# A change to a kernel

A Trainium2 kernel in Tile for eight cores. Each change is traced through the code before it is run; then its result is given, and at the end why.

## The inputs

From the reference program:

~~~python
kernel_name = 'mk_cond_seq_d1_seqx_r2_d9c5c8'
~~~

The reference program's inputs, by name, type and shape, before any split over the cores:

~~~text
x: bfloat16 [2, 2048, 512]
cond_1024: bfloat16 [2, 512]
L0_cond_Wc: bfloat16 [512, 3072]
L0_cond_bc: bfloat16 [3072]
L0_cond_Wq: bfloat16 [512, 512]
L0_cond_bq: bfloat16 [512]
L0_cond_Wk: bfloat16 [512, 512]
L0_cond_bk: bfloat16 [512]
L0_cond_Wv: bfloat16 [512, 512]
L0_cond_bv: bfloat16 [512]
L0_cond_Wo: bfloat16 [512, 512]
L0_cond_bo: bfloat16 [512]
L0_cond_W1: bfloat16 [512, 2048]
L0_cond_b1: bfloat16 [2048]
L0_cond_W2: bfloat16 [2048, 512]
L0_cond_b2: bfloat16 [512]
~~~

## The kernel

This version passes the check below.

~~~python
import contextlib
from concourse import bass, mybir
from concourse.libnrt import (
    TRN2_NUM_CORES_PER_NODE,
    PhysicalAddress,
    get_dma_mask_from_physical,
    logical_to_physical_core_id,
)
from concourse.kernels.custom_comms.operand import DstId, remote_transfer
BF = mybir.dt.bfloat16
F32 = mybir.dt.float32
ALU = mybir.AluOpType
AF = mybir.ActivationFunctionType
ET = mybir.EngineType
NODE = TRN2_NUM_CORES_PER_NODE
GROUPS = [list(range(8))]
S = 2048
H = 512
EPS = 1e-5
LMIN = 1e-26
LMAX = 1e30
BQ = [512, 512, 512, 256, 256]
SL = [0, 1, 2, 3, 3]
RO = [0, 0, 0, 0, 64]
BR = [n // 4 for n in BQ]
NQB = 5
NCH = 4
PLAIN = (0, 1, 2, 3, 4, 5, 8, 12, 13)
PSUM = bass.MemoryType.PSUM
def input_shard_spec():
    return {}
def _phys(arm, rank):
    node_id_4 = arm.node_id_4
    lg = arm.logical % NODE
    return logical_to_physical_core_id(lg - lg % 8 + rank, node_id_4 & 1, trn_type="TRN2")
def _pick(ps, pd, taken, n):
    free = get_dma_mask_from_physical(ps, pd) & ~taken
    mine = [e for e in range(16) if free >> e & 1][:n]
    assert len(mine) == n, (ps, pd, hex(free))
    return sum(1 << e for e in mine)
def kernel(tc, ins, outs):
    nc = tc.nc
    out = outs[0]
    ins = {k: v[(slice(None),) * len(v.shape)] for k, v in ins.items()}
    x = ins["x"].rearrange("b s f -> (b s) f")
    Wc, bc = ins["L0_cond_Wc"], ins["L0_cond_bc"]
    cond = ins["cond_1024"]
    Wq, Wk, Wv, Wo = (ins["L0_cond_W" + n] for n in "qkvo")
    bq, bk, bv, bo = (ins["L0_cond_b" + n] for n in "qkvo")
    W1, b1, W2, b2 = (ins["L0_cond_" + n] for n in ("W1", "b1", "W2", "b2"))
    pid = nc.sync.partition_id()
    bat = nc.sync.snap(pid // 4)
    grp = nc.sync.snap(pid % 4)
    es = contextlib.ExitStack()
    with es:
        es_r = es.enter_context(contextlib.ExitStack())
        es_m = contextlib.ExitStack()
        es_m.enter_context(tc.manual_schedule(engines={ET.PE, ET.Activation, ET.SP, ET.DVE, ET.Pool}))
        cst = es.enter_context(tc.tile_pool(name="cst", bufs=1))
        sm = es.enter_context(tc.tile_pool(name="sm", bufs=6))
        pp = es.enter_context(tc.tile_pool(name="pp", bufs=6))
        yp = es.enter_context(tc.tile_pool(name="yp", bufs=2))
        ps_s = es.enter_context(tc.tile_pool(name="ps_s", bufs=3, space=PSUM))
        ps_a = es.enter_context(tc.tile_pool(name="ps_a", bufs=1, space=PSUM))
        ps_m = es.enter_context(tc.tile_pool(name="ps_m", bufs=1, space=PSUM))
        early = contextlib.ExitStack()
        def T(shape, dt, name):
            return cst.tile(shape, dt, name=name)
        def mm(o, l, r, a, z, **kw):
            nc.tensor.matmul(o, l, r, start=a, stop=z, **kw)
        def bank(shape, dt):
            return ps_m.tile(shape, dt, name="ps")
        kT = [T([128, 512], BF, f"kT{c}") for c in range(NCH)]
        kS = [T([128, 512], BF, f"kS{c}") for c in range(NCH)]
        qT = [T([128, 512], BF, f"qT{c}") for c in range(NCH)]
        qS = [T([128, 512], BF, f"qS{c}") for c in range(NCH)]
        va = [T([128, 4, 4, 33], BF, f"va{c}") for c in range(NCH)]
        xnT = [T([128, 4, 512], BF, f"xnT{c}") for c in range(NCH)]
        wcgf = T([128, 16 * H], BF, "wcg")
        wcg = wcgf[:].rearrange("p (k n) -> p k n", k=4)
        wo = T([128, 4, H], BF, "wo")
        w1 = T([128, 4, 2048], BF, "w1")
        w2 = T([128, 16, H], BF, "w2")
        b1T = T([128, 16], BF, "b1T")
        bcT = T([128, 24], BF, "bcT")
        bcast = T([128, 4, H], BF, "bcast")
        xo = T([128, 4, H], BF, "xo")
        gath = [T([128, 8, H], BF, f"gath{q}") for q in range(3)]
        gath.append([wcgf[:, 2048 * i:2048 + 2048 * i].rearrange("p (a b) -> p a b", a=8) for i in range(2)])
        yall = T([128, 4, 4, 128], BF, "yall")
        bqkv = T([128, 3], BF, "bqkv")
        RL = T([128, 2 * NQB, 4, 2, 1], F32, "RL")
        flg = T([1, 8, 16], F32, "flg")
        nc.gpsimd.memset(RL[:], 1.0)
        onec = T([128, 1], F32, "onec")
        nc.gpsimd.memset(onec[:], 1.0)
        wmk = T([128, 4, 128], BF, "wmk")
        wmq = T([128, 4, 128], BF, "wmq")
        wmv = T([128, 4, 128], BF, "wmv")
        cT = T([128, 4], BF, "cT")
        xs = early.enter_context(tc.tile_pool(name="xs", bufs=16))
        ea = early.enter_context(tc.tile_pool(name="ea", bufs=1))
        xw = early.enter_context(tc.tile_pool(name="xw", bufs=4))
        wca = ea.tile([128, 4, 1024], BF, name="wca")
        wqkv = [ea.tile([128, 4, 128], BF, name=f"w{n}") for n in "qkv"]
        Wcv = Wc.rearrange("(k p) n -> p k n", p=128)
        bcv = bc.rearrange("(j p) -> p j", p=128)
        nc.scalar.dma_start(out=wca[:, :, 0:512], in_=Wcv[:, :, 0:512])
        tiny = T([128, 1], F32, "tiny")
        nc.vector.memset(tiny[:], 0.0)
        nc.scalar.activation(tiny[:], tiny[:], AF.Exp)
        xt = {}
        def load_x(t):
            xt[t] = xs.tile([128, H], BF, name="xx")
            nc.sync.dma_start(out=xt[t][:], in_=x[bass.ds(bat * S + t * 128, 128), :])
        def load_w(i, W):
            nc.sync.dma_start(out=wqkv[i][:], in_=W.rearrange("(k p) n -> p k n", p=128)[:, :, bass.ds(grp * 128, 128)])
        load_x(0)
        nc.sync.dma_start(out=cT[:], in_=cond[bass.ds(bat, 1), :].rearrange("o (k p) -> p (o k)", p=128))
        for t in range(1, 4):
            load_x(t)
        nc.sync.dma_start(out=wca[:, :, 512:1024], in_=Wcv[:, :, 512:1024])
        nc.sync.dma_start(out=bcT[:, 0:8], in_=bcv[:, 0:8])
        load_w(1, Wk)
        load_w(0, Wq)
        for i, bb in ((1, bk), (0, bq), (2, bv)):
            nc.sync.dma_start(out=bqkv[:, i:i + 1], in_=bb[bass.ds(grp * 128, 128)].unsqueeze(1))
        load_x(4)
        load_x(5)
        load_w(2, Wv)
        for t in range(6, 16):
            load_x(t)
        ident = T([128, 128], BF, "ident")
        nc.gpsimd.memset(ident[:], 0.0)
        nc.gpsimd.affine_select(out=ident[:], in_=ident[:], compare_op=ALU.not_equal, fill=1.0,
                                base=0, pattern=[[-1, 128]], channel_multiplier=1)
        mhalf = T([128, 4], F32, "mhalf")
        nc.gpsimd.memset(mhalf[:], -0.5)
        for c in range(NCH):
            nc.gpsimd.memset(va[c][:, :, :, 32:33], 1.0)
        warm = T([128, 512], BF, "warm")
        wps = [ps_a.tile([128, 512], F32, name="acc")]
        def warmup(n):
            ps = wps[0]
            for _ in range(n):
                mm(ps[:], warm[:, 0:128], warm[:], True, True)
        c6T = T([128, 24], F32, "c6T")
        def cond_cols(j0, j1, w, wo_):
            ps = bank([128, 512], F32)
            for j in range(j0, j1):
                for k in range(4):
                    mm(ps[:, j - j0:j - j0 + 1], w[:, k, j * 128 - wo_:(j + 1) * 128 - wo_], sT[:, k:k + 1], k == 0, k == 3)
            nc.vector.tensor_add(c6T[:, j0:j1], ps[:, 0:j1 - j0], bcT[:, j0:j1])
        def stats(src, mv, ro=slice(0, 128)):
            st = sm.tile([128, 6], F32, name="st")
            nc.vector.bn_stats(st[ro], src)
            nc.vector.bn_aggr(mv, st[ro])
        def rstd(mv, rs, n, ro=slice(0, 128)):
            ve = sm.tile([128, 4], F32, name="ve")
            nc.vector.tensor_scalar_add(ve[ro, 0:n], mv, EPS)
            nc.gpsimd.tensor_tensor(rs, ve[ro, 0:n], mhalf[ro, 0:n], op=ALU.pow)
        xnt = {}
        lnp = {}
        def ln_stats(p):
            mv = sm.tile([128, 4, 2], F32, name="mv")
            rs = sm.tile([128, 4], F32, name="rs")
            for i in range(2):
                stats(xt[2 * p + i][:], mv[:, i])
            rstd(mv[:, 0:2, 1], rs[:, 0:2], 2)
            lnp[p] = mv, rs
        def ln_norm(p, e1):
            mv, rs = lnp[p]
            for i, eng in ((0, nc.vector), (1, e1)):
                xnt[2 * p + i] = xw.tile([128, H], BF, name="xn")
                eng.tensor_scalar(xnt[2 * p + i][:], xt[2 * p + i][:], mv[:, i, 0:1], rs[:, i:i + 1],
                                  op0=ALU.subtract, op1=ALU.mult)
        def transposes(pt, t0):
            for i in range(2):
                for k in range(4):
                    nc.tensor.transpose(pt[:, k, i * 128:(i + 1) * 128], xnt[t0 + i][:, k * 128:(k + 1) * 128], ident[:])
        nc.vector.memset(warm[:], 0.0)
        warmup(16)
        mv0 = sm.tile([128, 4, 2], F32, name="mv")
        rs0 = sm.tile([128, 4], F32, name="rs")
        lnp[0] = mv0, rs0
        stats(xt[0][:], mv0[:, 0])
        stats(xt[1][:], mv0[:, 1])
        rstd(mv0[:, 0:2, 1], rs0[:, 0:2], 2)
        ec = T([128, 4], F32, "ec")
        rc = T([128, 4], F32, "rc")
        sT = T([128, 4], BF, "sT")
        def silu_c():
            nc.scalar.activation(ec[:], cT[:], AF.Exp, scale=-1.0)
            nc.vector.tensor_scalar_add(ec[:], ec[:], 1.0)
            nc.vector.reciprocal(rc[:], ec[:])
            nc.vector.tensor_mul(sT[:], rc[:], cT[:])
        silu_c()
        stats(xt[2][:], mv0[:, 2])
        ln_norm(0, nc.vector)
        stats(xt[3][:], mv0[:, 3])
        rstd(mv0[:, 2:4, 1], rs0[:, 2:4], 2)
        lnp[1] = mv0[:, 2:4], rs0[:, 2:4]
        pt0 = ps_s.tile([128, 2, 4, 256], BF, name="sp")
        transposes(pt0[:, 0], 0)
        nc.scalar.activation(xnT[0][:, :, 0:256], pt0[:, 0], AF.Copy)
        warmup(4)
        cond_cols(0, 8, wca, 0)
        sc1 = T([128, 4], F32, "sc1")
        nc.vector.tensor_scalar_add(sc1[:], c6T[:, 4:8], 1.0)
        shb = T([128, 4], BF, "shb")
        nc.vector.tensor_copy(shb[:], c6T[:, 0:4])
        ln_norm(1, nc.vector)
        warmup(2)
        transposes(pt0[:, 1], 2)
        psb = bank([128, 512], F32)
        for i in (1, 0, 2):
            for k in range(4):
                mm(psb[:, i:i + 1], wqkv[i][:, k], shb[:, k:k + 1], k == 0, k == 3)
        cqkv = T([128, 3], F32, "cqkv")
        for k in range(4):
            nc.scalar.activation(wmq[:, k, 0:128], wqkv[0][:, k], AF.Copy, scale=sc1[:, k:k + 1])
        for k in range(4):
            nc.vector.tensor_scalar_mul(wmk[:, k, 0:128], wqkv[1][:, k], sc1[:, k:k + 1])
        nc.vector.tensor_copy(xnT[0][:, :, 256:512], pt0[:, 1])
        nc.vector.tensor_add(cqkv[:], psb[:, 0:3], bqkv[:])
        for k in range(4):
            nc.gpsimd.tensor_scalar_mul(wmv[:, k], wqkv[2][:, k], sc1[:, k:k + 1])
        def proj(ps, w, o, c):
            for k in range(4):
                mm(ps, w[:, k, o:o + 128], xnT[c][:, k], k == 0, k == 3)
        warmup(4)
        pkk = ps_s.tile([128, 2, 512], F32, name="sp")
        pkq = ps_s.tile([128, 2, 512], F32, name="sp")
        proj(pkk[:, 0], wmk, 0, 0)
        proj(pkq[:, 0], wmq, 0, 0)
        ln_stats(2)
        nc.vector.tensor_scalar_add(kT[0][:], pkk[:, 0], cqkv[:, 1:2])
        nc.scalar.activation(qT[0][:], pkq[:, 0], AF.Identity, bias=cqkv[:, 0:1])
        ln_norm(2, nc.vector)
        ln_stats(3)
        half = {}
        def v_proj(c, hf):
            if hf == 0:
                half["v"] = bank([128, 4, 128], F32)
            ps = half["v"]
            for t in range(2 * hf, 2 * hf + 2):
                for k in range(4):
                    mm(ps[:, t], xnT[c][:, k, t * 128:(t + 1) * 128], wmv[:, k], k == 0, k == 3)
            if hf:
                nc.vector.tensor_copy(va[c][:, :, :, 0:32], ps[:].rearrange("p t (h d) -> p t h d", h=4))
        def chunk_T(c, h):
            if c == 1 and h == 1:
                pt = ps_a.tile([128, 4, 256], BF, name="acc")
            else:
                pt = bank([128, 4, 256], BF)
            transposes(pt, c * 4 + 2 * h)
            nc.vector.tensor_copy(xnT[c][:, :, h * 256:(h + 1) * 256], pt[:])
        def dup(dst, src):
            nc.sync.dma_start(out=dst[64:128, :], in_=src[0:64, :])
            nc.sync.dma_start(out=dst[0:64, :], in_=src[64:128, :])
        def chunk_P(w, dst, dS, i, c, hf):
            if hf == 0:
                half["p"] = bank([128, 512], F32)
            ps = half["p"]
            for k in range(2 * hf, 2 * hf + 2):
                mm(ps[:], w[:, k], xnT[c][:, k], k == 0, k == 3)
            if hf:
                nc.vector.tensor_scalar_add(dst[c][:], ps[:], cqkv[:, i:i + 1])
                dup(dS[c], dst[c])
        def chunk_K(c, hf):
            chunk_P(wmk, kT, kS, 1, c, hf)
            if hf:
                load_gates(c)
        def chunk_Q(c, hf):
            chunk_P(wmq, qT, qS, 0, c, hf)
        segs = [(0, [0]), (0, [1]), (1, [0]), (0, [2]), (1, [1]), (0, [3]), (1, [2, 3])]
        segs += [(q, [0, 1, 2, 3]) for q in range(2, NQB)]
        seq = []
        for q, cs in segs:
            step = 1024 // BQ[q]
            kts = range(cs[0] * 4, cs[-1] * 4 + 4, step)
            for pr in range(2):
                seq += [(q, pr, kt, kt == kts[0], kt == kts[-1], (cs[0] > 0, cs[-1] == 3)) for kt in kts]
        NIT = len(seq)
        slots = {}
        ptl = {}
        accs = {}
        accS = [[T([128, 4, 2, 33], F32, f"accS{q}{p}") for p in range(2)] for q in range(2)]
        ys = {}
        def qk_mm(tiles, q, pr, kt, plain):
            n = BQ[q]
            nk = 512 // n
            def qcols(t, r):
                if n == 512:
                    return t[r:r + 32, :]
                return t[r:r + 32, :].rearrange("p (s u c) -> p u s c", u=2, c=64)[:, q - 3]
            for kk in range(nk):
                for odd in range(2):
                    k1 = kt + odd * nk + kk
                    own = (pr == 0) != bool(odd) or plain
                    base = pr * 64 if plain else odd * 64
                    k_, q_ = (kT, qT) if own else (kS, qS)
                    for h in range(2):
                        r = base + h * 32
                        mm(tiles[odd][:, h, kk * n:(kk + 1) * n], k_[k1 // 4][r:r + 32, (k1 % 4) * 128:(k1 % 4 + 1) * 128],
                           qcols(q_[SL[q]], r), True, True, tile_position=(r, 0))
        def emit_qk(j):
            q, pr, kt = seq[j][:3]
            tiles = [ps_s.tile([128, 2, 512], F32, name="sp") for _ in range(2)]
            qk_mm(tiles, q, pr, kt, j in PLAIN)
            slots[j] = tiles
        def emit_exp(j, i):
            p = pp.tile([128, 2, 512], BF, name="p")
            nc.scalar.activation(p[:], slots[j][i][:], AF.Exp, scale=1.0 / 32.0)
            ptl[j, i] = p
        def emit_pv(j):
            q, pr, kt0, first, last, (cont, fin) = seq[j]
            ns = BQ[q] // 128
            nk = 4 // ns
            if first:
                accs[0] = ps_a.tile([128, 512], F32, name="acc")
            acc = accs[0][:, 0:264].rearrange("p (s h d) -> p s h d", s=4, h=2)
            for i in range(2):
                p = ptl.pop((j, i))
                for kk in range(nk):
                    kt = kt0 + i * nk + kk
                    for h in range(2):
                        for s in range(ns):
                            mm(acc[:, s, h], p[:, h, (kk * ns + s) * 128:(kk * ns + s + 1) * 128], va[kt // 4][:, kt % 4, pr * 2 + h],
                               first and i == 0 and kk == 0 and h == 0 and s == 0, last and i == 1 and kk == nk - 1,
                               skip_group_check=True)
            if not last:
                return
            src = acc
            if not fin or cont:
                src = accS[q][pr]
                if cont:
                    nc.vector.tensor_add(src[:], acc, src[:])
                else:
                    nc.vector.tensor_copy(src[:], acc)
                if not fin:
                    return
            if q not in ys:
                ys[q] = yp.tile([128, 4, 4, 32], BF, name="y")
            y = ys[q]
            rl = RL[:, 2 * q + pr, 0:ns]
            nc.vector.reciprocal(rl, src[:, 0:ns, :, 32:33])
            nc.vector.tensor_mul(y[:, 0:ns, pr * 2:pr * 2 + 2], src[:, 0:ns, :, 0:32], rl.broadcast_to([128, ns, 2, 32]))
        st = {}
        def y_T(q):
            ns = BQ[q] // 128
            if q == NQB - 1:
                pt = ps_s.tile([128, 2, 8, 128], BF, name="sp")[:, 0, 0:4]
            else:
                pt = bank([128, 4, 128], BF)
            for s in range(ns):
                nc.tensor.transpose(pt[:, s], ys[q][:, s].rearrange("p h d -> p (h d)"), ident[:])
            yT = yp.tile([128, 512], BF, name="yT")
            nc.vector.tensor_scalar_add(yT[:, 0:BQ[q]].rearrange("p (s f) -> p s f", f=128), pt[:, 0:ns], cqkv[:, 2:3])
            exchange(q, yT)
        def exchange(q, yT):
            tcc = st["cc"]
            arr = tcc.sems[q]
            R = BR[q]
            for arm in tc.SwitchCoreId([ET.Pool], n=4 * NODE):
                rank = arm.logical % 8
                me = arm.pa.phys
                taken = 0
                trs = []
                for s in range(4):
                    pd = _phys(arm, rank // 4 * 4 + s)
                    m = _pick(me, pd, taken, 4)
                    taken |= m
                    pa = PhysicalAddress.from_phys(pd)
                    trs.append(remote_transfer(dst_ids=[DstId(rid=arm.pa.rid, pnc=pa.pnc)], dma_engine_mask=m,
                                               remote_sem=arr.sem, src=yT[:, s * R:(s + 1) * R], dst=yall[:, SL[q], rank % 4, RO[q]:RO[q] + R]))
                tcc.remote_dma_fused(trs)
            tcc.wait_inc(arr, 16, acquire=[yall[:, SL[q], :, RO[q]:RO[q] + R]])
        def gather(q, ot, h0, n, sem):
            tcc = st["cc"]
            g = gath[q][h0 // 256] if n == 256 else gath[q]
            arr = tcc.sems[sem]
            inc = tcc.remote_dma_broadcast_einops(g[:], ot, remote_sem=arr, repeat="R p f -> S p R f")
            tcc.wait_inc(arr, inc, acquire=[g[:]])
            for b in range(2):
                nc.sync.dma_start(out=out[b, q * 512:q * 512 + 512, h0:h0 + n].rearrange("(s p) f -> p s f", p=128),
                                  in_=g[:, b * 4:b * 4 + 4])
        def mlp(q):
            d = st.setdefault("d34", {}) if q >= 3 else {}
            wk = st["wk"]
            R = BR[q]
            sl = SL[q]
            ro = slice(RO[q], RO[q] + R)
            al = slice(0, RO[q] + R)
            def wo_mm(i, ps=None):
                if i == 0:
                    d["wops"] = bank([128, 512], F32) if ps is None else ps
                ps = d["wops"]
                st["open"] = i == 0
                if q == 4 and i == 0:
                    mm(ps[al], ident[:], xo[:, sl], True, False)
                for g in range(2 * i, 2 * i + 2):
                    mm(ps[al], yall[:, sl, g, al], wo[:, g], g == 0 and q < 4, g == 3)
                if i == 0:
                    return
                if q < 3:
                    d["x1"] = wk.tile([128, H], F32, name="x1")
                elif q == 3:
                    d["x1"] = T([128, H], F32, "x1l")
                if q < 4:
                    x1 = d["x1"]
                    nc.vector.tensor_add(x1[ro], ps[ro], xo[ro, sl])
                else:
                    x1 = ps
                mv = sm.tile([128, 4, 2], F32, name="mv")
                rs = sm.tile([128, 4], F32, name="rs")
                stats(x1[ro], mv[ro, 0], ro)
                rstd(mv[ro, 0:1, 1], rs[ro, 0:1], 1, ro)
                d["mv"] = mv, rs
            def norm2():
                x1, (mv, rs) = d["x1"] if q < 4 else d["wops"], d["mv"]
                if q < 4:
                    d["xn"] = wk.tile([128, H], BF, name="xn2")
                xn = d["xn"]
                nc.vector.tensor_scalar(xn[ro], x1[ro], mv[ro, 0, 0:1], rs[ro, 0:1], op0=ALU.subtract, op1=ALU.mult)
            def add_b2():
                x1 = d["x1"]
                nc.vector.tensor_add(x1[ro], (x1 if q < 4 else d["wops"])[ro], gbias[ro, 1])
            d["add_b2"] = add_b2
            def tr():
                xn = d["xn"]
                if q == NQB - 1:
                    pts = [ps_s.tile([128, 2, 8, 128], BF, name="sp") for _ in range(2)]
                    pt = [pts[k % 2][:, 0, k // 2, al] for k in range(4)]
                else:
                    pt_ = bank([128, 4, 128], BF)
                    pt = [pt_[:, k, al] for k in range(4)]
                for k in range(4):
                    nc.tensor.transpose(pt[k], xn[al, k * 128:(k + 1) * 128], ident[al, al])
                if q == NQB - 1:
                    xm = d["xm"] = [wk.tile([128, 128], BF, name=f"xm{k}")[:, 0:R] for k in range(4)]
                else:
                    xm_ = wk.tile([128, 4, 128], BF, name="xm")
                    xm = d["xm"] = [xm_[:, k, 0:R] for k in range(4)]
                for k in range(4):
                    if q == NQB - 1 and k % 2:
                        nc.scalar.activation(xm[k], pt[k][:, ro], AF.Identity, scale=st["sc2"][:, k:k + 1], bias=c6T[:, 12 + k:13 + k])
                        continue
                    nc.vector.tensor_scalar(xm[k], pt[k][:, ro], st["sc2"][:, k:k + 1], c6T[:, 12 + k:13 + k], op0=ALU.mult, op1=ALU.add)
                if q < 4:
                    d["hb"] = wk.tile([128, 16, 128], F32, name="hb")
            def w1_mm(i, ph=None):
                m4 = i // 2
                if i % 2 == 0:
                    d["ph"] = bank([128, 4, 128], F32) if ph is None else ph.rearrange("p (m t) -> p m t", m=4)
                ph = d["ph"]
                st["open"] = i % 2 == 0
                for mmi in range(2 * (i % 2), 2 * (i % 2) + 2):
                    m = m4 * 4 + mmi
                    for k in range(4):
                        mm(ph[:, mmi, 0:R], w1[:, k, m * 128:(m + 1) * 128], d["xm"][k], k == 0, k == 3)
                if i % 2 == 0:
                    return
                nc.vector.tensor_tensor(d["hb"][:, m4 * 4:m4 * 4 + 4, ro], ph[:, :, 0:R],
                                        b1T[:, m4 * 4:m4 * 4 + 4].unsqueeze(2).broadcast_to([128, 4, R]), op=ALU.add)
            def gelu(a, z):
                if "hT" not in d:
                    d["hT"] = wk.tile([128, 16, 128], BF, name="hT")
                nc.scalar.activation(d["hT"][:, a:z, ro], d["hb"][:, a:z, ro], AF.Gelu)
            def w2_mm(i, n, po=None):
                if i == 0:
                    d["po"] = bank([128, 512], F32) if po is None else po
                st["open"] = i < n - 1
                for m in range(16 * i // n, 16 * (i + 1) // n):
                    mm(d["po"][:], d["hT"][:, m], w2[:, m], m == 0, m == 15)
                if i == n - 1:
                    ot = wk.tile([128, H], BF, name="ot")
                    nc.vector.tensor_add(ot[:], d["po"][:], d["x1"][:])
                    glist.append((q, ot[:]))
            def w2_tail(hf):
                c = slice(hf * 256, hf * 256 + 256)
                po = ps_s.tile([128, 2, 512], F32, name="sp")
                for m in range(16):
                    mm(po[:, 0, 0:256], d["hT"][:, m], w2[:, m, c], m == 0, m == 15)
                ot = wk.tile([128, 256], BF, name=f"ot{hf}")
                nc.vector.tensor_add(ot[:], po[:, 0, 0:256], d["x1"][:, c])
                gather(3, ot[:], hf * 256, 256, NQB + 3 + hf)
            st["w2_tail"] = w2_tail
            return wo_mm, tr, w1_mm, gelu, w2_mm, norm2, d["add_b2"]
        wl = {}
        out_rows = out[:, :, :].rearrange("b s f -> (b s) f")
        W1v = W1.rearrange("(k p) n -> p k n", p=128)
        W2v = W2.rearrange("(k p) n -> p k n", p=128)
        def load_gates(i):
            if i == 0:
                nc.sync.dma_start(out=wcg[:, :, 0:1024], in_=Wcv[:, :, 1024:2048])
            elif i == 1:
                nc.sync.dma_start(out=wcg[:, :, 1024:2048], in_=Wcv[:, :, 2048:3072])
                nc.sync.dma_start(out=bcT[:, 8:24], in_=bcv[:, 8:24])
                for i_, src in enumerate((bc[1024:1536], bc[2560:3072], bo, b2)):
                    nc.sync.dma_start(out=bcast[:, i_], in_=src.unsqueeze(0).broadcast_to([128, H]))
            elif i == 2:
                nc.sync.dma_start(out=wo[:], in_=Wo.rearrange("(k p) n -> p k n", p=128))
                nc.sync.dma_start(out=w1[:, :, 0:1024], in_=W1v[:, :, 0:1024])
            else:
                for q in range(4):
                    nc.sync.dma_start(out=xo[:, q], in_=x[bass.ds(bat * S + q * 512 + grp * 128, 128), :])
                nc.sync.dma_start(out=b1T[:], in_=b1.rearrange("(j p) -> p j", p=128))
                nc.sync.dma_start(out=w1[:, :, 1024:2048], in_=W1v[:, :, 1024:2048])
        def load_w2():
            for a in range(2):
                nc.sync.dma_start(out=w2[:, a * 8:a * 8 + 8], in_=W2v[:, a * 8:a * 8 + 8])
        gb = T([128, 2, H], BF, "gb")
        gbias = T([128, 2, H], BF, "gbias")
        sTb = T([128, 4, 128], BF, "sTb")
        nc.gpsimd.tensor_copy(sTb[:], sT[:].unsqueeze(2).broadcast_to([128, 4, 128]))
        def cond2():
            cond_cols(12, 20, wcg, 1024)
            sc2 = st["sc2"] = T([128, 4], F32, "sc2")
            nc.vector.tensor_scalar_add(sc2[:], c6T[:, 16:20], 1.0)
        def gate(i, hf):
            c0 = (0, 1536)[i]
            if hf == 0:
                half["g"] = bank([128, 512], F32)
            ps = half["g"]
            for k in range(2 * hf, 2 * hf + 2):
                mm(ps[:], sTb[:, k], wcg[:, k, c0:c0 + H], k == 0, k == 3)
            if hf == 0:
                return
            nc.vector.tensor_add(gb[:, i], ps[:], bcast[:, i])
            nc.vector.tensor_mul(gbias[:, i], gb[:, i], bcast[:, 2 + i])
        def scale_wo(k):
            nc.vector.tensor_mul(wo[:, k], wo[:, k], gb[:, 0])
        def add_xo(q):
            nc.vector.tensor_add(xo[:, q], xo[:, q], gbias[:, 0])
        def scale_w2(a):
            nc.vector.tensor_mul(w2[:, a], w2[:, a], gb[:, 1])
        forced = {}
        def at(it, fn, *a):
            forced.setdefault(it, []).append((fn, a))
        at(0, chunk_T, 1, 0)
        at(0, chunk_T, 1, 1)
        at(1, chunk_K, 1, 0)
        at(1, chunk_K, 1, 1)
        for it, fn, *a in ((2, v_proj, 1), (4, chunk_Q, 1), (6, chunk_T, 2), (8, chunk_K, 2), (10, v_proj, 2),
                           (12, chunk_T, 3), (14, chunk_K, 3), (16, v_proj, 3), (18, gate, 0), (20, gate, 1),
                           (22, chunk_Q, 2), (26, chunk_Q, 3)):
            at(it, fn, *a, 0)
            at(it + 1, fn, *a, 1)
        at(11, load_w2)
        at(25, y_T, 0)
        at(24, cond2)
        for k in range(4):
            at(20 + k, scale_wo, k)
        for q in range(4):
            at(21 + q, add_xo, q)
        for k in range(16):
            at(22 + k, scale_w2, k)
        pend = []
        def bg(start, gap, cost, fn, *a):
            pend.append((start, gap, cost, fn, a))
        def open_late():
            early.close()
            st["wk"] = es.enter_context(tc.tile_pool(name="wk", bufs=2))
            st["cc"] = es_m.enter_context(tc.collective(replica_groups=GROUPS, shared_outs=[yall[:], flg[:]] + [g[:] for g in gath[:-1] + gath[-1]], sems=2 * NQB + 2))
        ms = {}
        def add_mlp(q, start):
            def first():
                ms[q] = mlp(q)
                ms[q][0](0)
            bg(start, 1, 0.53, first)
            bg(0, 0, 0.53, lambda: ms[q][0](1))
            bg(0, 1, 0.0, lambda: ms[q][5]())
            bg(0, 1, 0.3, lambda: ms[q][1]())
            for m4 in range(8):
                if m4 == 6:
                    bg(0, 0, 0.0, lambda: ms[q][6]())
                bg(0, 1 if m4 == 0 else 0, 0.53 if q < 3 else 0.3, lambda m4=m4: ms[q][2](m4))
            def last():
                for q_ in (0, 1):
                    ms[q_][3](0, 8)
                    ms[q_][3](8, 16)
                for i in range(8):
                    ms[0][4](i, 8)
            if q == 1:
                bg(0, 1, 1.0, last)
                for i in range(8):
                    bg(0, 1 if i == 0 else 0, 0.53, lambda i=i: ms[1][4](i, 8))
        add_mlp(0, 28)
        add_mlp(1, 36)
        add_mlp(2, 51)
        add_mlp(3, 59)
        emit_qk(0)
        dup(kS[0], kT[0])
        dup(qS[0], qT[0])
        load_gates(0)
        v_proj(0, 0)
        v_proj(0, 1)
        ln_norm(3, nc.vector)
        after = {2: [(ln_stats, 4)], 3: [(ln_norm, 4), (ln_stats, 5)], 4: [(ln_norm, 5)],
                 6: [(ln_stats, 6)], 7: [(ln_norm, 6)], 10: [(ln_stats, 7)], 11: [(ln_norm, 7)]}
        glist = []
        def try_g(j):
            if glist and not (ylist and j >= min(ylist[0][0], 64) - 4):
                q, ot = glist.pop(0)
                gather(q, ot, 0, H, NQB + q)
        ylist = [(33, 1), (49, 2), (57, 3)]
        def try_y(j):
            if ylist and j >= ylist[0][0] and not st.get("open"):
                y_T(ylist.pop(0)[1])
                return 0.3
            return 0.0
        def check_range():
            rl = RL[:].rearrange("p a b c o -> p (a b c o)")
            n = 2 * NQB * 8
            g1 = T([128, n], F32, "g1")
            nc.vector.tensor_scalar(g1[:], rl, 1.0 / LMAX, None, op0=ALU.is_ge)
            g2 = T([128, n], F32, "g2")
            nc.vector.scalar_tensor_tensor(g2[:], rl, 1.0 / LMIN, g1[:], op0=ALU.is_le, op1=ALU.mult)
            g3 = sm.tile([128, 1], F32, name="g3")
            nc.vector.tensor_reduce(g3[:], g2[:], axis=mybir.AxisListType.X, op=ALU.add)
            st["g3"] = g3, n
        def check_send():
            g3, n = st["g3"]
            pf = st["pf"] = ps_s.tile([128, 2, 512], F32, name="sp")
            mm(pf[0:1, 0, 0:1], g3[:], onec[:], True, True)
        def check_bcast():
            pf = st["pf"]
            fs = T([1, 16], F32, "fs")
            nc.vector.tensor_copy(fs[:], pf[0:1, 0, 0:1].broadcast_to([1, 16]))
            tcc = st["cc"]
            arr = tcc.sems[2 * NQB + 1]
            inc = tcc.remote_dma_broadcast_einops(flg[:], fs[:], remote_sem=arr, repeat="R p f -> S p R f")
            tcc.wait_inc(arr, inc, acquire=[flg[:]])
        def check_read():
            n = st["g3"][1]
            tot = T([1, 1], F32, "tot")
            nc.vector.tensor_reduce(tot[:], flg[:, :, 0], axis=mybir.AxisListType.X, op=ALU.add)
            flag = st["flag"] = T([1, 1], mybir.dt.int32, "flag")
            nc.vector.tensor_scalar(flag[:], tot[:], 8.0 * 128 * n, None, op0=ALU.not_equal)
        def dummy(j, cols):
            while cols < (1150 if j > 24 else 700):
                mm(accs[0][:, 264:512], warm[:, 0:128], warm[:, 0:248], False, False, skip_group_check=True)
                cols += 248
        cols_of = {chunk_T: 1024, chunk_K: 1024, chunk_Q: 1024, v_proj: 1024, gate: 1024, y_T: 512}
        last_it = -10
        spent = 0.0
        def run_one(j):
            nonlocal last_it, spent
            _, _, cost, fn, a = pend.pop(0)
            fn(*a)
            last_it = j
            spent += cost
            return cost
        for j in range(NIT + 1):
            if j < NIT:
                emit_exp(j, 0)
            if j + 1 < NIT:
                emit_qk(j + 1)
            if j < NIT:
                emit_exp(j, 1)
            spent = max(spent - (1.05 if j < 58 else 1.5), -0.2)
            work = 0.0
            if st.get("open") and pend and pend[0][1] == 0 and spent < 0.35:
                work += run_one(j)
            fcols = sum(cols_of.get(fn, 0) for fn, _ in forced.get(j, ()))
            if 1 <= j < NIT and seq[j - 1][4]:
                ready = pend and j >= pend[0][0] and j - last_it >= pend[0][1] and spent < 0.35
                dummy(j - 1, fcols + (work + (pend[0][2] if ready else 0)) * 1930)
            if j >= 1:
                emit_pv(j - 1)
            for fn, a in forced.get(j, ()):
                fn(*a)
            for fn, p in after.get(j, ()):
                if fn is ln_norm:
                    fn(p, nc.gpsimd if p > 3 else nc.vector)
                else:
                    fn(p)
            if j == 24:
                open_late()
            try_g(j)
            y_ = try_y(j)
            work += y_
            spent += y_
            while pend and j >= pend[0][0] and j - last_it >= pend[0][1] and spent < 0.35:
                work += run_one(j)
                y_ = try_y(j)
                work += y_
                spent += y_
            if 0 < j < NIT and not seq[j - 1][4]:
                dummy(j - 1, fcols + work * 1930)
        y_T(NQB - 1)
        check_range()
        nc.scalar.activation(tiny[:], tiny[:], AF.Gelu)
        for i in range(4):
            ms[2][3](4 * i, 4 * i + 4)
        po2 = ps_a.tile([128, 512], F32, name="acc")
        for i in range(2):
            ms[2][4](i, 8, po2)
        for _, _, _, fn, a in pend:
            fn(*a)
        ms[3][3](0, 8)
        ms[3][3](8, 16)
        wo_mm, tr, w1_mm, gelu, w2_mm, norm2, add_b2 = mlp(NQB - 1)
        for i in range(2, 4):
            ms[2][4](i, 8)
        wo_mm(0)
        wo_mm(1)
        for i in range(4, 7):
            ms[2][4](i, 8)
        norm2()
        ms[2][4](7, 8)
        while glist:
            q, ot = glist.pop(0)
            gather(q, ot, 0, H, NQB + q)
        check_send()
        wps[0] = po2
        tr()
        add_b2()
        check_bcast()
        warmup(2)
        for m4 in range(4):
            ph = ps_s.tile([128, 2, 512], F32, name="sp")[:, 0]
            w1_mm(2 * m4, ph)
            w1_mm(2 * m4 + 1)
        for m4 in range(4):
            gelu(m4 * 4, m4 * 4 + 4)
        w2_tail = st["w2_tail"]
        w2_tail(0)
        w2_tail(1)
        check_read()
        es_m.close()
        def slow_path():
            wk = st["wk"]
            X = mybir.AxisListType.X
            wca2 = gath[0][:].rearrange("p a b -> p (a b)").rearrange("p (k n) -> p k n", k=4)
            ybuf = [gath[1][:].rearrange("p a b -> p (a b)"), gath[2][:].rearrange("p a b -> p (a b)")]
            nc.sync.dma_start(out=wcg, in_=Wcv[:, :, 1024:3072])
            nc.sync.dma_start(out=wca2, in_=Wcv[:, :, 0:1024])
            nc.sync.dma_start(out=bcT[:, 0:24], in_=bcv[:, 0:24])
            nc.sync.dma_start(out=wo[:], in_=Wo.rearrange("(k p) n -> p k n", p=128))
            nc.sync.dma_start(out=w2[:], in_=W2v)
            cv = T([128, 4], F32, "cv")
            pbuf = xo[:, 0:4].rearrange("p a (b c) -> p (a b) c", c=128)
            pT = yall[:, 0:4].rearrange("p a b c -> p (a b) c")
            qt = T([128, 128], BF, "qt")
            with tc.For_i(0, 2, 1) as b:
                nc.sync.dma_start(out=cT[:], in_=cond[bass.ds(b, 1), :].rearrange("o (k p) -> p (o k)", p=128))
                silu_c()
                cond_cols(0, 8, wca2, 0)
                cond_cols(12, 20, wcg, 1024)
                nc.vector.tensor_scalar_add(sc1[:], c6T[:, 4:8], 1.0)
                nc.vector.tensor_scalar_add(st["sc2"][:], c6T[:, 16:20], 1.0)
                nc.vector.tensor_copy(shb[:], c6T[:, 0:4])
                nc.vector.tensor_copy(sTb[:], sT[:].unsqueeze(2).broadcast_to([128, 4, 128]))
                for i, c0 in enumerate((0, 1536)):
                    ps = bank([128, 512], F32)
                    for k in range(4):
                        mm(ps[:], sTb[:, k], wcg[:, k, c0:c0 + H], k == 0, k == 3)
                    nc.vector.tensor_add(gb[:, i], ps[:], bcast[:, i])
                for c in range(NCH):
                    with tc.For_i(0, 4, 1) as t:
                        xx = wk.tile([128, H], BF, name="ot")
                        nc.sync.dma_start(out=xx[:], in_=x[bass.ds(b * S + c * 512 + t * 128, 128), :])
                        mv = sm.tile([128, 4, 2], F32, name="mv")
                        rs = sm.tile([128, 4], F32, name="rs")
                        stats(xx[:], mv[:, 0])
                        rstd(mv[:, 0:1, 1], rs[:, 0:1], 1)
                        xn = wk.tile([128, H], BF, name="xn2")
                        nc.vector.tensor_scalar(xn[:], xx[:], mv[:, 0, 0:1], rs[:, 0:1], op0=ALU.subtract, op1=ALU.mult)
                        pt = bank([128, 4, 128], BF)
                        for k in range(4):
                            nc.tensor.transpose(pt[:, k], xn[:, k * 128:(k + 1) * 128], ident[:])
                        nc.vector.tensor_copy(xnT[c][:, :, bass.ds(t * 128, 128)], pt[:])
                with tc.For_i(0, 4, 1) as g:
                    for i, (W, bb, w) in enumerate(((Wq, bq, wmq), (Wk, bk, wmk), (Wv, bv, wmv))):
                        nc.sync.dma_start(out=w[:], in_=W.rearrange("(k p) n -> p k n", p=128)[:, :, bass.ds(g * 128, 128)])
                        nc.sync.dma_start(out=bqkv[:, i:i + 1], in_=bb[bass.ds(g * 128, 128)].unsqueeze(1))
                    psb2 = bank([128, 512], F32)
                    for i, w in enumerate((wmq, wmk, wmv)):
                        for k in range(4):
                            mm(psb2[:, i:i + 1], w[:, k], shb[:, k:k + 1], k == 0, k == 3)
                    nc.vector.tensor_add(cqkv[:], psb2[:, 0:3], bqkv[:])
                    nc.vector.tensor_copy(cv[:, bass.ds(g, 1)], cqkv[:, 2:3])
                    for w in (wmq, wmk, wmv):
                        for k in range(4):
                            nc.vector.tensor_scalar_mul(w[:, k], w[:, k], sc1[:, k:k + 1])
                    for c in range(NCH):
                        for w, dst, i in ((wmk, kT, 1), (wmq, qT, 0)):
                            ps = bank([128, 512], F32)
                            proj(ps[:], w, 0, c)
                            nc.vector.tensor_scalar_add(dst[c][:], ps[:], cqkv[:, i:i + 1])
                        ps = bank([128, 4, 128], F32)
                        for t in range(4):
                            for k in range(4):
                                mm(ps[:, t], xnT[c][:, k, t * 128:(t + 1) * 128], wmv[:, k], k == 0, k == 3)
                        nc.vector.tensor_copy(va[c][:, :, :, 0:32], ps[:].rearrange("p t (h d) -> p t h d", h=4))
                    for c in range(NCH):
                        with tc.For_i(0, 4, 1) as t:
                            nc.vector.tensor_copy(qt[:], qT[c][:, bass.ds(t * 128, 128)])
                            for h in range(4):
                                r = h * 32
                                sps = [ps_s.tile([128, 2, 512], F32, name="sp") for _ in range(2)]
                                for j in range(4):
                                    mm(sps[j // 2][:, j % 2], qt[r:r + 32, :], kT[j][r:r + 32, :],
                                       True, True, tile_position=(r, 0))
                                m2 = sm.tile([128, 4], F32, name="m2")
                                for j in range(2):
                                    nc.vector.reduce_max(m2[:, j:j + 1], sps[j][:].rearrange("p a b -> p (a b)"), axis=X)
                                nc.vector.tensor_tensor(m2[:, 2:3], m2[:, 0:1], m2[:, 1:2], op=ALU.max)
                                nc.vector.tensor_scalar_mul(m2[:, 3:4], m2[:, 2:3], -1.0 / 32.0)
                                for j in range(2):
                                    nc.scalar.activation(pbuf[:, j * 8:j * 8 + 8], sps[j][:].rearrange("p a (c d) -> p (a c) d", d=128),
                                                         AF.Exp, scale=1.0 / 32.0, bias=m2[:, 3:4])
                                for j in range(2):
                                    pt = bank([128, 8, 128], BF)
                                    for kt in range(8):
                                        nc.tensor.transpose(pt[:, kt], pbuf[:, j * 8 + kt], ident[:])
                                    nc.vector.tensor_copy(pT[:, j * 8:j * 8 + 8], pt[:])
                                acc = ps_a.tile([128, 512], F32, name="acc")
                                for kt in range(16):
                                    mm(acc[:, 0:33], pT[:, kt], va[kt // 4][:, kt % 4, h], kt == 0, kt == 15)
                                rl = sm.tile([128, 1], F32, name="rlf")
                                nc.vector.reciprocal(rl[:], acc[:, 32:33])
                                nc.vector.tensor_scalar_mul(
                                    ybuf[c // 2][:, bass.ds(t * 512 + g * 128 + ((c % 2) * 2048 + h * 32), 32)],
                                    acc[:, 0:32], rl[:])
                for hf in range(2):
                    with tc.For_i(0, 8, 1) as t:
                        xx = wk.tile([128, H], BF, name="ot")
                        nc.sync.dma_start(out=xx[:], in_=x[bass.ds(b * S + hf * 1024 + t * 128, 128), :])
                        yc = wk.tile([128, H], BF, name="xn2")
                        nc.vector.tensor_copy(yc[:], ybuf[hf][:, bass.ds(t * 512, 512)])
                        pt = bank([128, 4, 128], BF)
                        for k in range(4):
                            nc.tensor.transpose(pt[:, k], yc[:, k * 128:(k + 1) * 128], ident[:])
                        xm = wk.tile([128, 4, 128], BF, name="xm")
                        for k in range(4):
                            nc.vector.tensor_scalar_add(xm[:, k], pt[:, k], cv[:, k:k + 1])
                        ps = bank([128, 512], F32)
                        for k in range(4):
                            mm(ps[:], xm[:, k], wo[:, k], k == 0, k == 3)
                        x1 = wk.tile([128, H], F32, name="x1")
                        nc.vector.tensor_add(x1[:], ps[:], bcast[:, 2])
                        nc.vector.tensor_mul(x1[:], x1[:], gb[:, 0])
                        nc.vector.tensor_add(x1[:], x1[:], xx[:])
                        mv = sm.tile([128, 4, 2], F32, name="mv")
                        rs = sm.tile([128, 4], F32, name="rs")
                        stats(x1[:], mv[:, 0])
                        rstd(mv[:, 0:1, 1], rs[:, 0:1], 1)
                        xn = wk.tile([128, H], BF, name="xn2")
                        nc.vector.tensor_scalar(xn[:], x1[:], mv[:, 0, 0:1], rs[:, 0:1], op0=ALU.subtract, op1=ALU.mult)
                        pt = bank([128, 4, 128], BF)
                        for k in range(4):
                            nc.tensor.transpose(pt[:, k], xn[:, k * 128:(k + 1) * 128], ident[:])
                        xm = wk.tile([128, 4, 128], BF, name="xm")
                        for k in range(4):
                            nc.vector.tensor_scalar(xm[:, k], pt[:, k], st["sc2"][:, k:k + 1], c6T[:, 12 + k:13 + k],
                                                    op0=ALU.mult, op1=ALU.add)
                        hb = wk.tile([128, 16, 128], F32, name="hb")
                        for m4 in range(4):
                            ph = bank([128, 4, 128], F32)
                            for i in range(4):
                                for k in range(4):
                                    m = m4 * 4 + i
                                    mm(ph[:, i], w1[:, k, m * 128:(m + 1) * 128], xm[:, k], k == 0, k == 3)
                            nc.vector.tensor_tensor(hb[:, m4 * 4:m4 * 4 + 4], ph[:],
                                                    b1T[:, m4 * 4:m4 * 4 + 4].unsqueeze(2).broadcast_to([128, 4, 128]), op=ALU.add)
                        hT = wk.tile([128, 16, 128], BF, name="hT")
                        nc.scalar.activation(hT[:], hb[:], AF.Gelu)
                        po = bank([128, 512], F32)
                        for m in range(16):
                            mm(po[:], hT[:, m], w2[:, m], m == 0, m == 15)
                        o1 = wk.tile([128, H], F32, name="x1")
                        nc.vector.tensor_add(o1[:], po[:], bcast[:, 3])
                        nc.vector.tensor_mul(o1[:], o1[:], gb[:, 1])
                        ot = wk.tile([128, H], BF, name="ot")
                        nc.vector.tensor_add(ot[:], o1[:], x1[:])
                        nc.sync.dma_start(out=out_rows[bass.ds(b * S + hf * 1024 + t * 128, 128), :], in_=ot[:])
        rv = nc.values_load(st["flag"][0:1, 0:1], min_val=0, max_val=1)
        with tc.If(rv != 0):
            slow_path()
~~~

## The check

Each version is built for the chip and then run in the instruction-level simulator with its race detector on. The run must end, and the outputs must be finite and agree with the reference within bounds. A version can fail by a data race, a semaphore race, a deadlock, NaN or inf, wrong values, a read of memory that it has not written, or a refusal by the build. The simulator fills memory that was never written with NaN and refuses most reads of bytes that still belong to an earlier tile. Tile gives a tile its slot at its first write; tiles of one tag take their slots in the order in which the code first writes them, while other ready work may be reordered; a deadlock over slots is found when the kernel is built. The race detector takes semaphore waits and drains, with what follows from them, as order. Queue order serves between TensorE's matmuls and transposes, except in the row-tile case below; on another engine it does not order a compute instruction's write after an earlier compute instruction's read, whatever the distance. It also counts as data races, when nothing orders them, two engines on one PSUM bank and 32-partition quadrant, reads included; two matmuls from different row tiles of one tiling mode into one bank and quadrant; and two Pool instructions in which different Q7 cores both read or both write the same 16 partitions, the cores being counted from each operand's start partition. A wait on an engine's compute instruction covers its earlier compute instructions. Most reads of SBUF or PSUM bytes last written under another tensor's name are refused, padding included.

## Change 1, to the kernel above

~~~diff
--- before.py
+++ after.py
@@ -386,7 +386,11 @@
                 nc.sync.dma_start(out=out[b, q * 512:q * 512 + 512, h0:h0 + n].rearrange("(s p) f -> p s f", p=128),
                                   in_=g[:, b * 4:b * 4 + 4])
         def mlp(q):
-            d = st.setdefault("d34", {}) if q >= 3 else {}
+            d = {}
+            if q == 3:
+                st["d34"] = d
+            elif q == 4:
+                d = {k: st["d34"][k] for k in ("x1", "xn", "hb")}
             wk = st["wk"]
             R = BR[q]
             sl = SL[q]
@@ -422,6 +426,11 @@
                 if q < 4:
                     d["xn"] = wk.tile([128, H], BF, name="xn2")
                 xn = d["xn"]
+                if q == 4:
+                    nb = sm.tile([128, 4], F32, name="ve")
+                    nc.vector.tensor_scalar(nb[ro, 0:1], mv[ro, 0, 0:1], rs[ro, 0:1], -1.0, op0=ALU.mult, op1=ALU.mult)
+                    nc.scalar.activation(xn[ro], x1[ro], AF.Identity, scale=rs[ro, 0:1], bias=nb[ro, 0:1])
+                    return
                 nc.vector.tensor_scalar(xn[ro], x1[ro], mv[ro, 0, 0:1], rs[ro, 0:1], op0=ALU.subtract, op1=ALU.mult)
             def add_b2():
                 x1 = d["x1"]
@@ -486,7 +495,7 @@
                 nc.vector.tensor_add(ot[:], po[:, 0, 0:256], d["x1"][:, c])
                 gather(3, ot[:], hf * 256, 256, NQB + 3 + hf)
             st["w2_tail"] = w2_tail
-            return wo_mm, tr, w1_mm, gelu, w2_mm, norm2, d["add_b2"]
+            return wo_mm, tr, w1_mm, gelu, w2_mm, norm2, d["add_b2"], d
         wl = {}
         out_rows = out[:, :, :].rearrange("b s f -> (b s) f")
         W1v = W1.rearrange("(k p) n -> p k n", p=128)
@@ -659,7 +668,7 @@
                 emit_qk(j + 1)
             if j < NIT:
                 emit_exp(j, 1)
-            spent = max(spent - (1.05 if j < 58 else 1.5), -0.2)
+            spent = max(spent - (1.05 if j < 58 else 2.0), -0.2)
             work = 0.0
             if st.get("open") and pend and pend[0][1] == 0 and spent < 0.35:
                 work += run_one(j)
@@ -695,15 +704,9 @@
         for i in range(4):
             ms[2][3](4 * i, 4 * i + 4)
         po2 = ps_a.tile([128, 512], F32, name="acc")
-        for i in range(2):
+        wo_mm, tr, w1_mm, gelu, w2_mm, norm2, add_b2, d4 = mlp(NQB - 1)
+        for i in range(4):
             ms[2][4](i, 8, po2)
-        for _, _, _, fn, a in pend:
-            fn(*a)
-        ms[3][3](0, 8)
-        ms[3][3](8, 16)
-        wo_mm, tr, w1_mm, gelu, w2_mm, norm2, add_b2 = mlp(NQB - 1)
-        for i in range(2, 4):
-            ms[2][4](i, 8)
         wo_mm(0)
         wo_mm(1)
         for i in range(4, 7):
@@ -714,6 +717,11 @@
             q, ot = glist.pop(0)
             gather(q, ot, 0, H, NQB + q)
         check_send()
+        for _, _, _, fn, a in pend:
+            fn(*a)
+        ms[3][3](0, 8)
+        ms[3][3](8, 16)
+        d4["hT"] = st["d34"]["hT"]
         wps[0] = po2
         tr()
         add_b2()
~~~

### Trace

1. The diff, hunk by hunk.
   - `mlp`: q=3 and q=4 no longer share one dictionary. q=4 takes a copy of `x1`, `xn` and `hb` from `st["d34"]` at call time.
   - `norm2`: for q=4 the DVE `tensor_scalar` becomes a DVE product into a `ve` tile of pool `sm`, plus a ScalarE Identity from PSUM `x1[ro]` to SBUF `xn[ro]`, rows 64 to 127.
   - `mlp` also returns `d`.
   - The decay of `spent` from j=58 on goes from 1.5 to 2.0.
   - Tail: `mlp(NQB - 1)` is called earlier, and four w2 pieces of block 2 go to `po2` before `wo_mm(0)`.
   - Tail: the flush of `pend` and the q=3 gelus move from before `wo_mm(0)` to after `check_send()`, followed by `d4["hT"] = st["d34"]["hT"]`. This touches the `ps` tag of `ps_m` (one slot).

2. First question: do the keys `x1`, `xn` and `hb` exist when `mlp(4)` copies them? They are set by q=3's `wo_mm(1)`, `norm2` and `tr`, so the background schedule must be run by hand. The segments give 4+4+4+4+4+4+8 = 32 iterations for q 0 and 1, then 16 for q=2 and 8 each for q=3 and q=4. So NIT = 64 and the loop runs j = 0 to 64.

3. Start of the background queue. At j=28 `spent` is -0.2. `first` of block 0 makes it 0.33, and the second wo piece makes it 0.86. j=29 runs norm2 (gap 1), j=30 `tr`, j=31 w1 pieces 0 and 1. Block 1 starts at 36, its `last` runs at 44, and its w2 pieces fill 45 to 49. Block 2 starts at 51: norm2 at 52, `tr` at 53, w1 pieces 0 and 1 at 54, 2 and 3 at 55.

4. The one rounding-sensitive point nearby is j=56, where `spent` is -0.18 + 0.53, close to 0.35.
   - If w1_5 also runs there, j=57 does `y_T(3)`, add_b2 and w1_6, and j=58 does w1_7.
   - If it does not, j=57 does w1_5 and `y_T(3)`, and j=58 does add_b2, w1_6 and w1_7.

   Both end block 2's entries at j=58. The similar points at 41 and 47 also rejoin within two iterations.

5. Block 3, start 59. With decay 2.0 `spent` falls to the floor of -0.2 on every j from 59 on.
   - j=59: `first` 0.33, wo piece 1 0.86.
   - j=60: norm2 (cost 0).
   - j=61: `tr`, 0.1.
   - j=62: w1_0 gives 0.1, w1_1 gives 0.4, which is not below 0.35.
   - j=63: w1_2 and w1_3.
   - j=64: w1_4 and w1_5.

   The loop then ends. The old 1.5 also reaches the floor (0.86-1.5 and 0.4-1.5 are both below -0.2), so the new constant changes nothing here. Left in `pend`: q=3's add_b2, w1_6 and w1_7. The copied keys exist, since `x1` came at 59, `xn` at 60 and `hb` at 61. The question of step 2 closes.

6. The `norm2` hunk. `nb` is written on DVE in rows 64:128 from `mv` and `rs`; `rs` comes from the Pool `pow`. ScalarE reads PSUM fp32, which the Trainium skill (PSUM) allows, and writes bf16 to SBUF. It computes `func(scale * in + bias)`, so rs·x − mean·rs equals the former (x − mean)·rs. Scale and bias are [64,1] fp32 pointers on the rows of the data. The tag `ve` has six bufs and the same shape as in `rstd`. No fault shows here.

7. Split dictionary. For q=4, `wo_mm(0)` sets `d4["wops"]`, `norm2` reads `d4["wops"]`, and `add_b2` reads `d["wops"]` into `x1[ro]`. `w2_tail` is last set by `mlp(4)`, so it uses `d4["hT"]` and `d4["x1"]`. `hT` is created by q=3's `ms[3][3](0, 8)` and assigned to `d4` before `gelu` is called, so q=4 does not make a second tile. The names resolve.

8. Block 2's w2 pieces: `for i in range(4): ms[2][4](i, 8, po2)` takes `po2` only at i=0, and later pieces use `d["po"]`. All lie in `ps_a`, apart from `ps_m`, so `wo_mm` may interleave with them. `st["open"]` no longer matters after the loop.

9. The moved flush against the slots of `ps_m`. `bank` is `ps_m.tile(shape, dt, name="ps")`, with `bufs=1`: one slot for all banks. The users in new emission order are:
   - `wo_mm(0)` of q=4: `d["wops"] = bank([128, 512], F32) if ps is None else ps`, with `ps` None. Call it W.
   - `wo_mm(1)` finishes W, and `stats` reads it on DVE.
   - `norm2()` reads W on ScalarE.
   - `check_send()` uses `ps_s`, not `ps_m`.
   - The flush: q=3 add_b2 (no bank), then w1_6 with `d["ph"] = bank([128, 4, 128], F32)`. Call it P. Its first write is a matmul, and w1_7 writes P too, after which DVE adds P into `hb`.
   - `tr()` of q=4 uses `ps_s`.
   - `add_b2()` of q=4: `nc.vector.tensor_add(x1[ro], (x1 if q < 4 else d["wops"])[ro], gbias[ro, 1])` reads W.

   Is W's last read before P's first write? It is not: `add_b2()` is emitted after the flush.

10. Can some other order free W? P takes its slot at its first write, which needs W released, and W's release depends on all its accessors, `add_b2` of q=4 included. That `add_b2` is a DVE instruction. Ahead of it in DVE's order is the `hb` add of w1_7, which needs P filled by TensorE. All five engines are under `tc.manual_schedule(engines={...})`, which here covers PE and DVE, so the emission order holds on them. `es_m.close()` comes after `check_read()`, so the tail is still inside it. TensorE has a second link: q=4's `tr` transposes stand behind w1_6, and DVE's scaling of those transposes stands before `add_b2`.

    The cycle is: w1_6 matmul waits for W's release; the release waits for q=4's `add_b2`; `add_b2` stands behind the `hb` add on DVE; the `hb` add waits for w1_6 and w1_7.

11. The former order as a cross-check on counts. There `for _, _, _, fn, a in pend` stood before `wo_mm(0)`, so P was filled and drained before W was written. After W no further `bank` was asked for until `slow_path`: q=4's `tr` takes `ps_s`, its `w1_mm` gets `ph` from `ps_s`, and `w2_tail` uses `ps_s`. So W could stay live until `add_b2`. The move breaks exactly this.

12. Could the flush be free of bank use? Only if w1_6 and w1_7 had run inside the loop. Each iteration from 62 to 64 admits two pieces at 0.3, because after the second `spent` is 0.4; six of eight pieces run. The open-flag path does not help, since after an odd piece `st["open"]` is False. The two pieces therefore remain on either rounding branch.

13. Remaining places. `gelu` for q=3 follows w1_7 in the flush and reads columns 0:64 of `hb`. q=4's w1 later writes columns 64:128 of the same tile. `check_bcast` and `warmup(2)` into `po2` are unchanged, and `po2`'s read by `ms[2][4](7, 8)` precedes that warmup. Nothing fails earlier than step 10.

14. Weighing. The arithmetic change and the dictionary split hold up. The moved flush asks for the single `ps` slot while q=4's `wops` still awaits a read that is queued behind the consumer of that very slot. This is certain under the fixed engine order and is met when the slots are assigned at build. The forecast is a deadlock.

Verdict before the run: it deadlocks (chance of passing: 4 in 100).

### Result

The version deadlocked.

~~~text
concourse.bass_interp.DeadlockException: Deadlock detected!
Tile ps_5708 (needed by I-5709, InstMatmult from kernel.py::70) is waiting for a slot of tag 'ps' (without tag= or offset=, a tile's tag is its name) of pool 'ps_m' (bufs=1); all of that tag's slots are held by ps_5674.
If the tiles on a line above must be live at the same time, raise bufs= for their tag or give some of them another tag.
Core 0, ins I-5710, InstMatmult from kernel.py::70 deadlocked waiting for instruction I-5709, InstMatmult from kernel.py::70 to start in instruction I-5710
Core 0, ins I-5711, InstMatmult from kernel.py::70 deadlocked waiting for instruction I-5710, InstMatmult from kernel.py::70 to start in instruction I-5711
Core 0, ins I-5716, InstMatmult from kernel.py::70 deadlocked waiting for instruction I-5715, InstMatmult from concourse/kernels/
~~~

## Trying a fix

Steps 9 and 10 found this fault. In the message ps_5674 is their W, `d["wops"]` of q=4, and ps_5708 is P, whose first matmul I-5709 starts w1_6 in the flush. `ps_m` has bufs=1, so W's last reader, `add_b2()`, must be emitted before that flush.

~~~diff
--- before.py
+++ after.py
@@ -718,4 +718,5 @@
             gather(q, ot, 0, H, NQB + q)
         check_send()
+        add_b2()
         for _, _, _, fn, a in pend:
             fn(*a)
@@ -725,5 +726,4 @@
         wps[0] = po2
         tr()
-        add_b2()
         check_bcast()
         warmup(2)
~~~

W's readers, `stats`, `norm2` and `add_b2`, now all precede w1_6 in emission, so the slot frees without P. The norm of q=4 reads `wops`, not `x1`, and q=3's `add_b2` touches only rows 0:64, so the move changes no value. In `ps_s`, `pf` and the two tiles of `tr` still fill three slots, and `pf` is read before the next request. A fault in the untested ScalarE norm or split dictionary remains the main risk. Chance of passing: 89 in 100.

The patched version passed the check.

The run confirms that reading W before the flush clears the deadlock; the patched version was not run on a chip. The patch cures the fault and keeps the late flush. In it w1_6 still waits for `norm2` and `add_b2` to finish reading W. "Must be emitted before that flush" is too strong: W could instead have lived outside `ps_m`. The decay of 2.0 and the ScalarE norm passed only together, neither tested alone.

## Why change 1 failed

The deciding rule is that a slot is reused only after its holder's last access. It decides here because the code's `bufs=1` leaves no other slot, and the message shows the wait for a slot of that tag. With emission order fixed per engine and a single slot for the tag, a last access placed on one engine behind the next tile's own consumer can never come.

The original kernel flushed `pend` before `wo_mm(0)`, so each `ps` tile was drained before the next was asked for. Block 4's `wops` could then wait for its late `add_b2()`, since nothing requested that tag again before `slow_path`.

On a chip. The build stops while the instructions are being ordered, so no program exists and nothing reaches a chip.

The trace in hindsight. Step 10 decided it, and it holds, as does the count of step 5 that leaves `add_b2`, `w1_6` and `w1_7` in `pend`.

Step 10 rested on `tc.manual_schedule` holding emission order, whose body is not printed; the build's stop agrees with it. The patched version's pass bears out steps 6 and 7 for the checker: the ScalarE form of `norm2` and the split dictionary both remain in it.

To carry over. When a block of work is moved past the creation of a tile whose tag can run out of slots, as a single-slot tag does at once, list every request for that tag between the tile's first write and its last access. Include work left in a queue, counting what the loop really leaves there.
